# A change to a kernel

A Trainium2 kernel in raw Bass. Each change is traced through the code before it is run; then its result is given, and at the end why.

## The inputs

From the reference program:

~~~python
kernel_name = 'mk_audio_tower_d1_tok_audfeat256_r4_86b171'
~~~

The reference program's inputs, by name, type and shape:

~~~text
x: float32 [16, 750, 64]
L0_tok_score_proj: float32 [64, 1]
L0_attn_qkv_w: float32 [64, 192]
L0_attn_qkv_b: float32 [192]
L0_attn_proj_w: float32 [64, 64]
L0_attn_proj_b: float32 [64]
L0_attn_rpb_table: float32 [127, 8]
L0_ffn_Wq_pk: float32 [64, 512]
L0_ffn_pk_keys: float32 [2, 64, 8, 32]
L0_ffn_Wq: float32 [64, 512]
L0_ffn_keys_table: float32 [32768, 64]
L0_ffn_values_table: float32 [32768, 64]
L0_ffn_Wo: float32 [512, 64]
~~~

## The kernel

This version passes the check below. Parts that the changes do not touch are left out, as marked.

~~~python
BATCH, TOKENS, PICKED, DIM, HEADS = 16, 750, 375, 64, 8
TP = 125
NT = PICKED // TP
XT = TOKENS // TP
DH = DIM // HEADS
LAST_REL = 126
KEYS, KEY_DIM, TOPK = 64, 32, 16
CAND = sum(17 // (i + 1) for i in range(17))
PER_HEAD = KEYS * KEYS // 128
COMBOS = 4
TIE = 1e-37
SPAN = 100.0
# ... lines 13 to 17 left out
NC = COMBOS * len(SUMMED)
UNITS = len(FETCHED) * NT
LOCAL = [[h % 4 for h in FETCHED if h // 4 == g] for g in range(2)]
HELD = [sum(h // 4 == g for h in SUMMED) for g in range(2)]
ROW_STARTS = [sum(17 // (i + 1) for i in range(r)) for r in range(TOPK)]
UNIT = [(h, it) for h in FETCHED for it in range(NT)]
EARLY = 2
# ... lines 25 to 31 stand in the diff
    s += [("G", ("hot", t), 1.2) for t in range(XT)]
    s += [("T", ("pick", it), 1.31, ("hot", XT - 1)) for it in range(NT)] + [("A", ("h1",), .3)]
    s += norm_steps(1)
    s += [("T", ("v",), .65), ("A", ("v",), .3), ("V", ("v_lo",), .27)]
    for g in range(2):
        s += [("T", ("q", g), .63, ("v_lo",) if g == 0 else ("o1", 0, 1)), ("T", ("k", g), .63), ("A", ("q", g), .36, ("q", g)), ("A", ("k", g), .36, ("k", g)),
# ... lines 38 to 46 stand in the diff
                s += [("A", ("ptc", g, n - 1), .36, ("pt", g, n - 1))]
            if n < 12:
                s += [("A", ("p", g, n), .55, ("low", g, n))]
            if n:
                s += [("V", ("pt_lo", g, n - 1), .46, ("ptc", g, n - 1))]
        s += [("T", ("pv_end", g), 1.3, ("pt_lo", g, 11)), ("V", ("rz", g), .22)]
        s += [("V", (what, g, pair), .17 if what == "o1_sum" else .12) for what in ("o1_sum", "o1") for pair in range(2)]
    s += [("T", ("o1t",), .33), ("A", ("o1t",), .36), ("T", ("proj",), .65), ("V", ("h2",), .27)]
    s += norm_steps(2)
    return s
# ... lines 57 to 60 left out
def topk_steps(g):
    s = [("T", ("qpk", g, p), .63) for p in range(2)] + [("A", ("qpk", g, p), .36, ("qpk", g, p)) for p in range(2)]
    for it in range(NT):
        s += [("T", ("sim", g, it), .86, ("qpk", g, 1))] + [("A", ("sim", g, it), .48)]
    ordered = [2 * hh + q for hh in LOCAL[g] for q in range(2)]
    n = len(LOCAL[g])
    def first_half(it):
        return ([("V", ("max_a", g, it, q), .134, ("sim", g, it)) for q in range(8)] + [("V", ("idx_a", g, it, q), .203) for q in ordered] +
                [("V", ("cut_a", g, it, q), .195) for q in range(8)])
    s += first_half(0)
    kept = [q for q in range(8) if q // 2 not in LOCAL[g]]
    for it in range(NT):
        s += [("V", ("max_b", g, it, q), .134) for q in range(8)] + [("V", ("idx_b", g, it, q), .203) for q in ordered]
        s += [("V", ("cut_b", g, it, q), .195) for q in kept] + [("V", ("max_c", g, it), .46)]
        s += [("G", ("cand", g, it, i), .19) for i in range(7)]
        s += [("V", ("delta", g, it), .12, ("max_c", g, it)), ("V", ("row_key", g, it), .12), ("V", ("col_key", g, it), .1)]
        if it + 1 < NT:
            s += first_half(it + 1)
        s += [("V", ("cmax_a", g, it, q), .122, ("cand", g, it, 6)) for q in range(4)] + [("V", ("pos_a", g, it, q), .19) for q in LOCAL[g]]
        s += [("V", ("ccut_a", g, it, q), .182) for q in range(4)]
        s += [("V", ("cmax_b", g, it, q), .122) for q in range(4)] + [("V", ("pos_b", g, it, q), .19) for q in LOCAL[g]]
        s += [("V", ("ccut_b", g, it, q), .182) for q in range(4) if q not in LOCAL[g]] + [("V", ("cmax_c", g, it), .22)]
        s += [("V", (what, g, it), .11) for what in ("mid", "floor", "thr", "off1", "off0", "diff")]
        s += [("G", ("shift", g, it), .275 * HELD[g], ("off0", g, it)), ("G", ("clamp", g, it), .275 * HELD[g]), ("A", ("hi", g, it), .11 * HELD[g]),
              ("G", ("lo", g, it), .32 * HELD[g]), ("A", ("wexp", g, it), .25, ("diff", g, it))]
        whole, half = .07 + .267 * n, .07 + .15 * n
        s += [("V", ("row_ge", g, it), whole, ("diff", g, it)), ("V", ("row_mul", g, it), half), ("V", ("row_sum", g, it), whole), ("V", ("mark", g, it), .12),
              ("V", ("col_ge", g, it), whole), ("V", ("col_mul", g, it), half), ("V", ("col_sum", g, it), whole), ("V", ("index", g, it), .1)]
        s += [("V", ("zk", g, it), .15, ("wexp", g, it)), ("V", ("rzk", g, it), .1), ("V", ("wnorm", g, it), .1)]
    return s
# ... lines 91 to 102 left out
def unit_steps(n):
    s = [("G", ("rows", n, k), ROW_US, *((("rows", n, k - 1),) if k else ())) for k in range(TOPK)]
    for half in range(2):
        k0 = HALF * half
# ... lines 107 to 112 left out
FETCH_EARLY = [x for n in range(EARLY) for x in unit_steps(n)]
FETCH_LATE = [x for n in range(EARLY, UNITS) for x in unit_steps(n)]
FETCH = FETCH_EARLY + FETCH_LATE
FRONT = select_steps()
PARTS = [0] + [[step[1] for step in FRONT].index(("q", g)) for g in range(2)] + [len(FRONT)]
def front_part(i):
    return FRONT[PARTS[i]:PARTS[i + 1]]
# ... lines 120 to 130 left out
def needs(thread, name):
# ... lines 132 to 144 left out
    if thread == "back":
        if name[0] == "kvt" or (name[0] == "knt" and name[1] in FETCHED):
            h = name[1]
            bank = ("o2", h - 1) if h % 2 else ("acc", (h // 2 - 1) % 4)
            return [("back", bank, -(h == 0)), ("dense", ("kv_copy", SUMMED.index(h)), 0) if h in SUMMED else ("fetch", ("kvg", UNIT.index((h, NT - 1))), 0)]
        return {("keep_xn2",): [("back", ("q2", 3), -1)], ("keep_h2",): [("back", ("acc", 3), -1)], ("q2", 0): [("back", ("keep_xn2",), 0)],
                ("acc", 0): [("back", ("keep_h2",), 0)]}.get(name, [])
    if thread == "fetch":
        n, k = name[1], name[2] if len(name) > 2 else 0
        if name[0] == "rows" and k % HALF == 0:
            free = [("fetch", ("sum1", (n - 1) % UNITS, k // HALF), -(n == 0))]
            return free + [("top", ("index", UNIT[n][0] // 4, UNIT[n][1]), 0)] * (k == 0)
        if name[0] == "scale" and k == 0:
# ... lines 158 to 166 left out
def lanes_of(kind):
    lanes = [("combo", n // NC, combo_steps(n), max(8 * n - 14, 0), 8 * n - 4) for n in range(1, NC + (kind != "last"))]
    lanes += [("fetch", 0, FETCH_LATE, *FETCH_SLOTS[0])]
    if kind != "first":
        lanes += [("back", -1, head_steps(h), *BACK_SLOTS[h]) for h in (6, 7)]
    lanes += [("back", 0, BACK[:1], *KEEP_SLOTS[0]), ("back", 0, BACK[1:2], *KEEP_SLOTS[1])]
    lanes += [("back", 0, head_steps(h), *BACK_SLOTS[h]) for h in range(6)]
    lanes += [("top", 0, topk_steps(1), *TOP_SLOTS[1])]
    if kind != "last":
        lanes += [("front", 1, front_part(2), *FRONT_SLOTS[2])]
    if kind in ("first", "mid"):
        lanes += [("front", 2, front_part(0), *FRONT_SLOTS[0])]
    if kind != "last":
        lanes += [("top", 1, topk_steps(0), *TOP_SLOTS[0]), ("fetch", 1, FETCH_EARLY, *FETCH_SLOTS[1])]
    if kind in ("first", "mid"):
        lanes += [("front", 2, front_part(1), *FRONT_SLOTS[1])]
    return lanes
BACK_SLOTS = ((39, 66), (75, 98), (95, 107), (121, 131), (134, 165), (173, 191), (11, 40), (19, 29))
KEEP_SLOTS = ((38, 49), (40, 69))
FRONT_SLOTS = ((72, 73), (122, 191), (19, 75))
# ... lines 187 to 193 stand in the diff
        for engine, name, cost, *follows in steps:
            after_ = [own[f] for f in follows or [previous] if f in own] + [(t, f, batch + ahead) for t, f, ahead in needs(thread, name)]
            queue.setdefault((thread, engine), []).append((at, name, cost, after_, batch))
            own[name] = last_of[thread, name, batch] = (thread, engine, name, batch)
            previous = name
    while any(queue.values()):
        best = None
        for (thread, engine), steps in queue.items():
            if not steps:
                continue
            at, name, cost, after_, batch = steps[0]
            ends = [end.get(f if len(f) == 4 else last_of[f]) if len(f) == 4 or f in last_of else 0. for f in after_]
            if None not in ends:
                start = max(ends + [free[engine]])
                best = min(best or (1e9,), (start, at, thread, engine))
        start, at, thread, engine = best
        at, name, cost, after_, batch = queue[thread, engine].pop(0)
        free[engine] = start + cost
# ... lines 212 to 214 left out
def timeline_of(kind, told=None):
    lanes = lanes_of(kind)
# ... lines 217 to 219 left out
    for thread, batch, steps, first, last in lanes:
# ... lines 221 to 228 left out
    free = dict.fromkeys("TVAG", 0.)
# ... lines 230 to 258 left out
    while any(at_dense[e] < SLOTS for e in "TVA") or any(head[k] < len(queue[k]) for k in queue):
# ... lines 260 to 299 left out
        if best is None:
            waiting = [(max(r, free[e]), k, e) for e in "TVAG" for k in queue if k[1] == e and head[k] < len(queue[k]) and not (e == "A" and at_dense[e] % PER_HEAD == 2)
# ... lines 302 to 333 left out
        free[e] = done
# ... lines 335 to 337 left out
def build_kernel(nc, x, score_proj, qkv_w, qkv_b, proj_w, proj_b, rpb, wq_pk, pk_keys, wq, kv_table, wo, out):
# ... lines 339 to 342 left out
    ALU, ACT, AX = mybir.AluOpType, mybir.ActivationFunctionType, mybir.AxisListType
    with ExitStack() as ctx:
# ... lines 345 to 350 left out
        ident = sb("ident", [128, 128])
        ident16 = sb("ident16", [128, 128], F16)
        identb = sb("identb", [128, 128], BF16)
        flip = sb("flip", [127, 127])
# ... lines 355 to 366 left out
        hankel = sb("hankel", [TP, HEADS, 126])
# ... lines 368 to 375 left out
        q_hi, qT, k_hi, kT = (attn[:, 0:750].bitcast(F16)[:, i * PICKED:(i + 1) * PICKED] for i in range(4))
        prob = attn[0:TP, 750:1500].rearrange("p (n r) -> p n r", n=2)
        probT = attn[0:TP, 1500:2250].bitcast(F16).rearrange("p (n s r) -> p n s r", n=2, s=2)
# ... lines 379 to 388 left out
        low = sb("low", [TP, 2])
# ... lines 390 to 395 left out
        qpkT = sb("qpkT", [128, 2, PICKED])
        sims = sb("sims", [TP, NT, 4, 2, KEYS])
        parts = sb("parts", [TP, 2, NT, 2, max(HELD), 2, 2, KEYS // 2], F16)
        left = sb("left", [TP, 8, KEYS])
        top = sb("top", [TP, NT, 8, 17])
# ... lines 401 to 408 left out
        halves = sb("halves", [128, 2, PICKED], F16)
        weight = sb("weight", [128, 4, PICKED])
        kvT = sb("kvT", [128, 2, PICKED])
        kv = sb("kv", [TP, NT, 128])
        knT = sb("knT", [128, PICKED])
        q2T = sb("q2T", [128, PICKED])
        prob2 = sb("prob2", [TP, 2, PICKED])
# ... lines 416 to 434 left out
        row_consts = sb("row_consts", [TP, TOPK])
        col_consts = sb("col_consts", [TP, len(FETCHED), TOPK])
        row_index = sb("row_index", [TP, len(FETCHED), NT, TOPK], U32)
        picked_rows = sb("picked_rows", [TP, TOPK, 2 * DIM])
        wkn = sb("wkn", [TP, len(FETCHED), NT, TOPK])
        odd_sum = sb("odd_sum", [TP, 2 * DIM])
        kvg = sb("kvg", [TP, len(FETCHED), NT, 2 * DIM])
# ... lines 442 to 447 stand in the diff
        done["fetch", "V"], done["fetch", "A"] = sem("fetch_V"), sem("fetch_A")
        rows_landed = [sem("rows_landed0"), sem("rows_landed1")]
        combo_done = {e: sem(f"combo_{e}") for e in "TA"}
        pair_scores, pair_exps, pair_weights, pair_sums = sem("pair_scores"), sem("pair_exps"), sem("pair_weights"), sem("pair_sums")
        kv_copied = sem("kv_copied")
        x_loaded, stored = sem("x_loaded"), sem("stored")
        weights_loaded, bias_loaded, hankel_loaded = sem("weights_loaded"), sem("bias_loaded"), sem("hankel_loaded")
# ... lines 455 to 484 left out
        def part_of(gr, it, s):
            return parts[:, gr, it, :, 0:HELD[gr], :, s, :].rearrange("p g h q k -> p (h q) g k")
# ... lines 487 to 506 left out
        def run(eng, engine, steps, dense, flush, start=None):
# ... lines 508 to 521 left out
        def _(sp):
# ... lines 523 to 536 left out
            for k in range(2):
                for g in range(2):
                    sp.dma_start(w_qk[0:64, k, g, :, 0:DH], qkv[:, k, g]).then_inc(s, 16)
                    sp.dma_start(w_qk[64:65, k, g, :, 0:DH], qkvb[:, k, g]).then_inc(s, 16)
# ... lines 541 to 549 left out
            for h in range(HEADS):
                row = ext[h:h + 1, :]
                sp.dma_start(hankel[:, h, :], bass.AP(row.tensor, row.offset, [row.ap[0], [1, TP], [1, 126]])).then_inc(hankel_loaded, 16)
# ... lines 553 to 568 left out
        def _(pool):
# ... lines 570 to 634 left out
            CAND_ROWS = [(0, 1, 17), (1, 1, 8), (2, 1, 5), (3, 1, 4), (4, 1, 3), (5, 3, 2), (8, 9, 1)]
            def cand_(b, gr, it, r):
# ... lines 637 to 639 left out
                at = sum(a * c for _, a, c in CAND_ROWS[:r])
# ... lines 641 to 646 left out
                g.tensor_tensor(stat[:, 4, :], stat[:, 3, :], half[:, :], ALU.pow).then_inc(done["front", "G"], 1)
# ... lines 648 to 652 left out
                g.tensor_tensor(v, v, o, ALU.add).then_inc(done["top", "G"], 1)
# ... lines 654 to 656 left out
                g.tensor_scalar(v, v, -60000.0, None, ALU.max).then_inc(done["top", "G"], 1)
            def lo(b, gr, it):
                pool.wait_ge(*reached("top", "A", "hi", gr, it, b=b))
                g.tensor_tensor(part_of(gr, it, 1), quarters(gr, it), part_of(gr, it, 0), ALU.subtract).then_inc(tG, 1)
# ... lines 661 to 663 left out
                g.tensor_copy(xn2k[:, :], xn2[:, :]).then_inc(done["back", "G"], 1)
# ... lines 665 to 675 left out
                g.tensor_copy(result[:, :, :], h2[:, :, :]).then_inc(done["back", "G"], 1)
# ... lines 677 to 680 left out
        def _(pe):
            mm, tr = nc.tensor.matmul, nc.tensor.transpose
            fT, tT, bT = (done[thread, "T"] for thread in ("front", "top", "back"))
            pe.wait_ge(weights_loaded, N_WEIGHTS)
            pe.wait_ge(const_pool, CONSTS)
            mm(fa[0:HEADS, 0:127], rel_tab[:, :], flip[:, :], start=True, stop=True).then_inc(const_pe, 1)
            for q in range(2):
                for gr in range(2):
                    last = tr(fb[:, (q * 2 + gr) * 64:(q * 2 + gr) * 64 + 64], attn[0:64, q * 256 + gr * 128:q * 256 + gr * 128 + 128], ident[0:64, 0:64])
# ... lines 690 to 693 left out
            def rowbc(b):
                pe.wait_ge(*reached("front", "V", "score", b=b))
                after(pe, "top", "A", "sim", 0, 2, b=b - 1)
                for t in range(XT):
                    last = tr(fa2[t // 3][0:TP, t % 3 * TP:t % 3 * TP + TP], score[:, t:t + 1].broadcast_to([TP, TP]), ident[0:TP, 0:TP])
                last.then_inc(fT, 1)
            def pick(b, it):
                if it == 0:
                    pe.wait_ge(*reached("front", "G", "hot", XT - 1, b=b))
                for t in range(XT):
                    last = mm(fa[0:TP, it * DIM:it * DIM + DIM], hot[:, t, it * TP:it * TP + TP], xg[:, t, :], start=(t == 0), stop=(t == XT - 1))
                last.then_inc(fT, 1)
            def xnt(b, i):
                after_alone(pe, "front", "V", "xn", i, b=b)
                for it in range(NT):
                    last = tr(fb[0:64, it * TP:it * TP + TP], xn[:, it, :], ident[0:TP, 0:TP])
                last.then_inc(fT, 1)
            def v(b):
                pe.wait_ge(*reached("front", "A", "xnt", 1, b=b))
                for it in range(NT):
                    last = mm(fa[0:TP, it * DIM:it * DIM + DIM], xnT[:, it * TP:it * TP + TP], w_v[:, :], start=True, stop=True)
                last.then_inc(fT, 1)
            def qk_proj(which, bank):
                def f(b, gr):
                    if which == 0:
                        if gr == 0:
                            pe.wait_ge(*reached("front", "V", "v_lo", b=b))
                            after(pe, "top", "A", "sim", 0, 2, b=b - 1)
                        else:
                            pe.wait_ge(*reached("front", "V", "o1_sum", 0, 1, b=b))
                            after(pe, "top", "A", "sim", 1, 2, b=b - 1)
                    elif gr == 1:
                        pe.wait_ge(*reached("front", "V", "pt_lo", 0, 11, b=b))
                    mm(bank[:, 0:PICKED], w_qk[:, which, gr].rearrange("p h d -> p (h d)"), xnT[:, :], start=True, stop=True).then_inc(fT, 1)
                return f
            def pv(gr, n):
                hh, it = n // NT, n % NT
                at = 384 + it * 32 + hh % 2 * 2 * DH
                o = fa2[hh // 2][0:TP, at:at + 2 * DH]
                for jt in range(NT):
                    mm(o, probT[:, n % 2, 0, jt * TP:jt * TP + TP], vtok[:, jt, gr * 4 + hh].rearrange("p s d -> p (s d)"), start=(jt == 0), stop=(jt == NT - 1))
                for jt in range(NT):
                    last = mm(o[:, 0:DH], probT[:, n % 2, 1, jt * TP:jt * TP + TP], vtok[:, jt, gr * 4 + hh, 0, :], start=False, stop=True, skip_group_check=True)
                return last
            def qk(b, gr, n):
# ... lines 739 to 766 stand in the diff
                pv(gr, 10)
                pv(gr, 11).then_inc(fT, 1)
            def o1t(b):
                after_alone(pe, "front", "V", "o1", 1, 1, b=b)
                for it in range(NT):
                    last = tr(fb[0:64, it * TP:it * TP + TP], o1[:, it, :], ident[0:TP, 0:TP])
                last.then_inc(fT, 1)
            def proj(b):
                pe.wait_ge(*reached("front", "A", "o1t", b=b))
                for it in range(NT):
                    last = mm(fa[0:TP, it * DIM:it * DIM + DIM], xnT[:, it * TP:it * TP + TP], w_proj[:, :], start=True, stop=True)
                last.then_inc(fT, 1)
            def qpk(b, gr, p):
                if gr == 0:
                    pe.wait_ge(*reached("front", "A", "xnt", 2, b=b))
                elif p == 0:
# ... lines 783 to 786 left out
                mm(fa2[p][:, 0:PICKED], w_pk[:, col:col + 128], xn2[:, :], start=True, stop=True).then_inc(tT, 1)
            def sim(b, gr, it):
# ... lines 789 to 791 left out
                bank = fa2[it % 2]
                for q in range(2):
                    p = 1 - q
                    last = mm(bank[0:TP, q * 256:q * 256 + 256], qpkT[:, p, it * TP:it * TP + TP],
                              w_keys[:, p * 2 + gr].rearrange("p h k -> p (h k)"), start=True, stop=True)
                last.then_inc(tT, 1)
            def combo(b, n):
# ... lines 799 to 802 left out
                for it in range(NT):
                    own = parts[:, h // 4, it, :, n // COMBOS - HELD[0] * (h // 4)]
                    if gk == ah:
                        last = mm(combo_bank[:, it * TP:it * TP + TP], own[:, gk].rearrange("p q s k -> p (q s k)"), ident16[0:TP, 0:TP], start=True, stop=True)
                    else:
                        for q, g_ in ((0, gk), (1, ah)):
                            last = mm(combo_bank[64 * q:64 * q + 64, it * TP:it * TP + TP], own[:, g_, q].rearrange("p s k -> p (s k)"), ident16[0:TP, 0:TP], start=True, stop=True)
                last.then_inc(combo_done["T"], 1)
            def out_mm(b, u):
# ... lines 812 to 819 left out
                mm(kv_bank[:, 0:PICKED], t, weight[:, u % 4, :], start=(tile == 0), stop=(tile == PER_HEAD - 1)).then_inc(pair_sums, 1)
            def dense(b, u):
                if u % 8 == 0:
                    pe.wait_ge(combo_done["A"], b * NC + u // 8 + 1)
                mm(score_bank(u)[:, 0:PICKED], sel[:, u % 8, :], halves[:, u // 8 % 2, :], start=True, stop=True).then_inc(pair_scores, 1)
# ... lines 825 to 845 left out
            def knt(b, h):
                if h in SUMMED:
                    pe.wait_ge(*reached("back", "V", "kvn", h, b=b))
                else:
                    pe.wait_ge(*reached("fetch", "V", "kvg", UNIT.index((h, NT - 1)), b=b))
# ... lines 851 to 854 left out
            def q2(b, j):
                pe.wait_ge(*reached("back", "A", "knt", 2 * j, b=b))
                pe.wait_ge(*reached("back", "G", "keep_xn2", b=b))
                mm(back_bank[:, 0:PICKED], w_q2[:, j * 128:j * 128 + 128], xn2k[:, :], start=True, stop=True).then_inc(bT, 1)
# ... lines 859 to 902 left out
        def _(act):
            fA, tA, bA = (done[thread, "A"] for thread in ("front", "top", "back"))
            def copy(out, in_, s, scale=1.0):
                nc.scalar.activation(out, in_, ACT.Copy, scale=scale).then_inc(s, 1)
            act.wait_ge(const_pe, 2)
            act.wait_ge(zeroed, 2)
            for q in range(2):
                for gr in range(2):
                    for hh in range(4):
                        at = (q * 2 + gr) * 64
                        last = nc.scalar.activation(w_keys[32 * hh:32 * hh + 32, q * 2 + gr, hh, :], fb[32 * hh:32 * hh + 32, at:at + 64], ACT.Copy)
            last.then_inc(const_act, 1)
            act.wait_ge(const_pool, CONSTS)
            def eneg(b):
                act.wait_ge(*reached("front", "V", "score", b=b))
                after(act, "front", "V", "den", b=b - 1)
                nc.scalar.activation(eneg_, score, ACT.Exp, scale=-1.0).then_inc(fA, 1)
            def h1_(b):
                act.wait_ge(*reached("front", "T", "pick", NT - 1, b=b))
                after(act, "front", "V", "h2", b=b - 1)
                copy(h1[:, :, :], fa[0:TP, 0:NT * DIM].rearrange("p (t f) -> p t f", t=NT), fA)
            def xnt(b, i):
# ... lines 925 to 930 left out
                copy((xnT[0:64, :], xn2[:, :])[i - 1], fb[0:64, 0:PICKED], fA)
            def v(b):
                act.wait_ge(*reached("front", "T", "v", b=b))
                after(act, "front", "T", "pv_end", 1, b=b - 1)
                copy(vtok[:, :, :, 0, :].rearrange("p t h d -> p (t h) d"), fa[0:TP, 0:NT * DIM].rearrange("p (n d) -> p n d", d=DH), fA)
            def q(b, gr):
                act.wait_ge(*reached("front", "T", "q", gr, b=b))
                copy(q_hi, fa[:, 0:PICKED], fA)
            def k(b, gr):
                act.wait_ge(*reached("front", "T", "k", gr, b=b))
                copy(k_hi, fb[:, 0:PICKED], fA)
            def p(b, gr, n):
                act.wait_ge(*reached("front", "V", "low", gr, n, b=b))
                if n >= 2:
# ... lines 945 to 956 stand in the diff
            def qpk(b, gr, p):
                act.wait_ge(*reached("top", "T", "qpk", gr, p, b=b))
                copy(qpkT[:, p, :], fa2[p][:, 0:PICKED], tA)
            def sim(b, gr, it):
                act.wait_ge(*reached("top", "T", "sim", gr, it, b=b))
                after(act, "top", "G", "lo", 1 - gr, it, b=b - (gr == 0))
                copy(sims[:, it].rearrange("p h q k -> p q h k"), fa2[it % 2][0:TP, :].rearrange("p (q h k) -> p q h k", q=2, h=4), tA)
            def hi(b, gr, it):
                act.wait_ge(*reached("top", "G", "clamp", gr, it, b=b))
                wait(act, combo_done["T"], (b - 1) * NC + COMBOS * sum(h < 4 * gr + 4 for h in SUMMED))
                copy(part_of(gr, it, 0), quarters(gr, it), tA)
            def wexp(b, gr, it):
                act.wait_ge(*reached("top", "V", "diff", gr, it, b=b))
                heads = slice(4 * it, 4 * it + 4)
                nc.scalar.activation(wke[:, gr, heads], wk[:, heads, :], ACT.Exp, bias=shift[0:TP, :]).then_inc(tA, 1)
            def combo(b, n):
                wait(act, combo_done["T"], b * NC + n + 1)
                wait(act, pair_scores, b * SLOTS + 8 * (n - 1))
                copy(halves[:, n % 2, :], combo_bank[:, 0:PICKED], combo_done["A"])
            def dense(b, u):
                if u % PER_HEAD == 2 and u > 2:
                    kv_copy(b, u // PER_HEAD - 1)
                elif u == 2 and (not isinstance(b, int) or b > 0):
                    kv_copy(b - 1, len(SUMMED) - 1)
                act.wait_ge(pair_scores, b * SLOTS + u + 1)
                nc.scalar.activation(weight[:, u % 4, :], score_bank(u)[:, 0:PICKED], ACT.Exp, bias=shift[:, :]).then_inc(pair_exps, 1)
            def kv_copy(b, i):
# ... lines 984 to 989 left out
                copy(kvT[:, i % 2, :], kv_bank[:, 0:PICKED], kv_copied)
            def flush(b):
                kv_copy(b, len(SUMMED) - 1)
            def scale(b, n, k):
# ... lines 994 to 998 left out
                copy(picked_rows[:, k, :], picked_rows[:, k, :], done["fetch", "A"], scale=wkn[:, FETCHED.index(h), it, k:k + 1])
# ... lines 1000 to 1006 left out
            def p2(b, h, r):
                act.wait_ge(*reached("back", "V", "low2", h, r, b=b))
                for it, at, n in (((0, 0, TP), (1, TP, 2 * TP)) if r == 0 else ((2, 0, 3 * TP),)):
                    last = nc.scalar.activation(prob2[:, r, at:at + n], back_bank[0:TP, at:at + n], ACT.Exp, bias=low2[:, it:it + 1], scale=-1.0,
                                                accum_out=z2[:, it:it + 1])
# ... lines 1012 to 1024 left out
        def _(dve):
            V = nc.vector
            fV, tV, bV = (done[thread, "V"] for thread in ("front", "top", "back"))
# ... lines 1028 to 1030 left out
            V.tensor_copy(ext0, fa[0:HEADS, 0:1]).then_inc(const_dve0, 1)
            dve.wait_ge(const_dve0, 1)
            V.tensor_scalar(ext[:, 123:250], fa[0:HEADS, 0:127], ext0, -1.0, ALU.subtract, ALU.mult).then_inc(const_dve, 2)
            dve.wait_ge(weights_loaded, N_WEIGHTS)
            for k, factor in enumerate((DH ** -0.5, -1.0)):
                first = w_qk[:, k, :, :, 0:DH].rearrange("p g h d -> p (g h) d")
                for copy_ in (1, 2):
                    V.tensor_scalar(w_qk[:, k, :, :, copy_ * DH:copy_ * DH + DH].rearrange("p g h d -> p (g h) d"), first, factor, None, ALU.mult).then_inc(heads_scaled, 1)
# ... lines 1039 to 1042 left out
            for k, rows_ in enumerate((2, 1)):
                V.tensor_reduce(is_lo[:, k:k + 1], ident[:, :].rearrange("p (h d) -> p h d", h=4)[:, :, rows_ * DH:rows_ * DH + DH], AX.XY, ALU.add).then_inc(split_ready, 1)
            dve.wait_ge(split_ready, 2)
            def score_(b):
                dve.wait_ge(*reached("front", "G", "score_mul", b=b))
                after(dve, "front", "T", "rowbc", b=b - 1)
                V.tensor_reduce(score, xw[:, :, :], AX.X, ALU.add).then_inc(fV, 1)
            def den_(b):
                dve.wait_ge(*reached("front", "A", "eneg", b=b))
                V.tensor_scalar(den, eneg, 1.0, None, ALU.add).then_inc(fV, 1)
            def gate_(b):
                dve.wait_ge(*reached("front", "V", "den", b=b))
                V.reciprocal(gate, den).then_inc(fV, 1)
            def rank_(b, t, part):
# ... lines 1057 to 1060 left out
                at, lag = part * 375, (5 - t) * TP
                V.scalar_tensor_tensor(out=junk[:, at:at + 375], in0=fa2[part][0:TP, 0:375], scalar=score[:, t:t + 1],
                                       in1=ties[:, lag + at:lag + at + 375], op0=ALU.subtract, op1=ALU.is_gt,
                                       accum_out=rank2[:, part * 6 + t:part * 6 + t + 1]).then_inc(fV, 1)
            rank2 = small[:, 42:54]
            def ranks(b):
                dve.wait_ge(*reached("front", "V", "rank", XT - 1, 1, b=b))
                V.tensor_tensor(rank, rank2[:, 0:6], rank2[:, 6:12], ALU.add).then_inc(fV, 1)
            def rows(i):
                return (h1, h2)[i - 1]
            def sum_(b, i):
# ... lines 1072 to 1075 left out
                V.tensor_reduce(stat[:, 0, :], rows(i)[:, :, :], AX.X, ALU.add).then_inc(fV, 1)
            def mean(b, i):
                dve.wait_ge(*reached("front", "V", "sum", i, b=b))
                V.tensor_scalar(stat[:, 1, :], stat[:, 0, :], 1.0 / DIM, None, ALU.mult).then_inc(fV, 1)
            def wide(ap):
                return ap.unsqueeze(2).broadcast_to([TP, NT, DIM])
            def cen_(b, i):
                dve.wait_ge(*reached("front", "V", "mean", i, b=b))
                V.tensor_tensor(cen[:, :, :], rows(i)[:, :, :], wide(stat[:, 1, :]), ALU.subtract).then_inc(fV, 1)
            def var(b, i):
                dve.wait_ge(*reached("front", "G", "sq", i, b=b))
                V.tensor_reduce(stat[:, 2, :], sq[:, :, :], AX.X, ALU.add).then_inc(fV, 1)
            def veps(b, i):
                dve.wait_ge(*reached("front", "V", "var", i, b=b))
                V.tensor_scalar(stat[:, 3, :], stat[:, 2, :], 1.0 / DIM, 1e-5, ALU.mult, ALU.add).then_inc(fV, 1)
            def xn_(b, i):
                dve.wait_ge(*reached("front", "G", "rstd", i, b=b))
                after(dve, "front", "T", "xnt", 3 - i, b=b - (i == 1))
                V.tensor_tensor(xn[:, :, :], cen[:, :, :], wide(stat[:, 4, :]), ALU.mult).then_inc(fV, 1)
            def split(which, bank, hi_, out_):
                def f(b, gr):
                    dve.wait_ge(*reached("front", "A", which, gr, b=b))
                    V.scalar_tensor_tensor(out=out_, in0=hi_, scalar=is_lo[:, "qk".index(which):"qk".index(which) + 1], in1=bank[:, 0:PICKED],
                                           op0=ALU.mult, op1=ALU.subtract).then_inc(fV, 1)
# ... lines 1100 to 1106 stand in the diff
            def v_lo(b):
                dve.wait_ge(*reached("front", "A", "v", b=b))
                V.tensor_tensor(vtok[:, :, :, 1, :].rearrange("p t h d -> p (t h) d"), fa[0:TP, 0:NT * DIM].rearrange("p (n d) -> p n d", d=DH),
# ... lines 1110 to 1116 stand in the diff
                parts = fa2[pair][0:TP, 384:480].rearrange("p (n s d) -> p n d s", s=2, d=DH)
                V.tensor_reduce(o1_whole[:, pair].rearrange("p t h d -> p (t h) d"), parts, AX.X, ALU.add).then_inc(fV, 1)
            def o1_(b, gr, pair):
                dve.wait_ge(*reached("front", "V", "o1_sum", gr, pair, b=b))
                dve.wait_ge(*reached("front", "V", "rz", gr, b=b))
                after(dve, "front", "T", "o1t", b=b - 1)
                at = gr * 32 + pair * 2 * DH
                V.tensor_tensor(o1[:, :, at:at + 2 * DH].rearrange("p t (h d) -> p t h d", h=2), o1_whole[:, pair],
                                rz[:, gr * 12:gr * 12 + 12].rearrange("p (t h) -> p t h", t=NT)[:, :, 2 * pair:2 * pair + 2].unsqueeze(3).broadcast_to([TP, NT, 2, DH]),
                                ALU.mult).then_inc(fV, 1)
            def h2_(b):
                dve.wait_ge(*reached("front", "T", "proj", b=b))
                after(dve, "back", "G", "keep_h2", b=b - 1)
                V.tensor_tensor(h2[:, :, :], h1[:, :, :], fa[0:TP, 0:NT * DIM].rearrange("p (t f) -> p t f", t=NT), ALU.add).then_inc(fV, 1)
# ... lines 1131 to 1136 left out
            def idx_a(b, gr, it, q):
                at = 2 * LOCAL[gr].index(q // 2) + q % 2
                if at == 0:
                    after_alone(dve, "top", "V", "max_a", gr, it, 7, b=b)
                V.max_index(order_u[:, at, 1:9], top[:, it, q, 0:8], group(gr, it, q)).then_inc(tV, 1)
            def idx_b(b, gr, it, q):
                at = 2 * LOCAL[gr].index(q // 2) + q % 2
                if at == 0:
                    after_alone(dve, "top", "V", "max_b", gr, it, 7, b=b)
                V.max_index(order_u[:, at, 9:17], top[:, it, q, 8:16], left[:, q, :]).then_inc(tV, 1)
            def pos_a(b, gr, it, q):
                at = LOCAL[gr].index(q)
                if at == 0:
                    after_alone(dve, "top", "V", "cmax_a", gr, it, 3, b=b)
                V.max_index(pos_u[:, at, 0:8], best[:, it, q, 0:8], cand[:, q, :]).then_inc(tV, 1)
            def pos_b(b, gr, it, q):
                at = LOCAL[gr].index(q)
                if at == 0:
                    after_alone(dve, "top", "V", "cmax_b", gr, it, 3, b=b)
                V.max_index(pos_u[:, at, 8:16], best[:, it, q, 8:16], cand[:, q, :]).then_inc(tV, 1)
# ... lines 1157 to 1168 left out
            def max_c(b, gr, it):
                dve.wait_ge(*reached("top", "V", "cut_b", gr, it, 5, b=b))
                V.tensor_reduce(top[:, it, 0:6, 16:17].rearrange("p q o -> p (q o)"), left[:, 0:6, :], AX.X, ALU.max).then_inc(tV, 1)
# ... lines 1172 to 1187 left out
            def cmax_c(b, gr, it):
                dve.wait_ge(*reached("top", "V", "ccut_b", gr, it, 2, b=b))
                V.tensor_reduce(best[:, it, 0:3, 16:17].rearrange("p h o -> p (h o)"), cand[:, 0:3, :], AX.X, ALU.max).then_inc(tV, 1)
# ... lines 1191 to 1206 left out
            def off0(b, gr, it):
                dve.wait_ge(*reached("top", "V", "thr", gr, it, b=b))
                V.tensor_tensor(off[:, heads_of(it), 1], top2[:, heads_of(it), 0, 0], cut[:, 2, heads_of(it)], ALU.subtract).then_inc(tV, 1)
# ... lines 1210 to 1218 left out
            def delta_(b, gr, it):
                n = len(LOCAL[gr])
                dve.wait_ge(*reached("top", "V", "idx_b", gr, it, 2 * LOCAL[gr][-1] + 1, b=b))
                V.tensor_tensor(delta[:, 0:n].rearrange("p n q k -> p (n q) k"), order_u[:, 0:2 * n, 1:1 + TOPK], order_u[:, 0:2 * n, 0:TOPK],
                                ALU.subtract).then_inc(tV, 1)
# ... lines 1224 to 1237 left out
            def row_sum(b, gr, it):
                dve.wait_ge(*reached("top", "V", "row_mul", gr, it, b=b))
                V.tensor_reduce(sums[:, 0:len(LOCAL[gr])], grid(gr), AX.X, ALU.add).then_inc(tV, 1)
# ... lines 1241 to 1250 left out
            def col_sum(b, gr, it):
                dve.wait_ge(*reached("top", "V", "col_mul", gr, it, b=b))
                V.tensor_reduce(sums[:, 0:len(LOCAL[gr])], grid(gr), AX.X, ALU.add).then_inc(tV, 1)
# ... lines 1254 to 1257 left out
            def diff(b, gr, it):
                dve.wait_ge(*reached("top", "V", "thr", gr, it, b=b))
                V.tensor_tensor(wk[:, heads_of(it), :], best2[:, heads_of(it), 0:16], cut[:, 2, heads_of(it)].unsqueeze(2).broadcast_to([TP, 4, TOPK]),
                                ALU.subtract).then_inc(tV, 1)
            def zk_(b, gr, it):
                dve.wait_ge(*reached("top", "A", "wexp", gr, it, b=b))
                V.tensor_reduce(zk[:, heads_of(it)], wke[:, gr, heads_of(it)], AX.X, ALU.add).then_inc(tV, 1)
# ... lines 1265 to 1268 left out
            def wnorm(b, gr, it):
                dve.wait_ge(*reached("top", "V", "rzk", gr, it, b=b))
                hh = 4 * it + LOCAL[gr][0]
                after(dve, "fetch", "A", "scale", UNIT.index((4 * gr + LOCAL[gr][0], it)), TOPK - 1, b=b - 1)
                V.tensor_scalar(wkn[:, gr, it, :], wke[:, gr, hh, :], rzk[:, gr, hh:hh + 1], None, ALU.mult).then_inc(tV, 1)
            def sum4(b, n, half):
                k = HALF * half
                dve.wait_ge(*reached("fetch", "A", "scale", n, k + HALF - 1, b=b))
                V.tensor_tensor(picked_rows[:, k:k + 4, :], picked_rows[:, k:k + 4, :], picked_rows[:, k + 4:k + 8, :], ALU.add).then_inc(done["fetch", "V"], 1)
            def sum2(b, n, half):
                k = HALF * half
                dve.wait_ge(*reached("fetch", "V", "sum4", n, half, b=b))
                V.tensor_tensor(picked_rows[:, k:k + 2, :], picked_rows[:, k:k + 2, :], picked_rows[:, k + 2:k + 4, :], ALU.add).then_inc(done["fetch", "V"], 1)
            def sum1(b, n, half):
                h, it = UNIT[n]
                k = HALF * half
                dve.wait_ge(*reached("fetch", "V", "sum2", n, half, b=b))
                if half == 0 and it == 0:
                    after(dve, "back", "T", "pv2", h, b=b - 1)
                V.tensor_tensor(odd_sum[:, :] if half else kvg[:, FETCHED.index(h), it, :], picked_rows[:, k, :], picked_rows[:, k + 1, :], ALU.add).then_inc(done["fetch", "V"], 1)
            def kvg_(b, n):
                h, it = UNIT[n]
                i = FETCHED.index(h)
                dve.wait_ge(*reached("fetch", "V", "sum1", n, 1, b=b))
                V.tensor_tensor(kvg[:, i, it, :], kvg[:, i, it, :], odd_sum[:, :], ALU.add).then_inc(done["fetch", "V"], 1)
# ... lines 1294 to 1304 left out
            def low2_(b, h, r):
                dve.wait_ge(*reached("back", "T", "qk2", h, r, b=b))
                if r == 0:
                    V.tensor_reduce(low2[:, 0:1], back_bank[0:TP, 0:TP], AX.X, ALU.min)
                    V.tensor_reduce(low2[:, 1:2], back_bank[0:TP, TP:3 * TP], AX.X, ALU.min).then_inc(bV, 1)
                else:
                    V.tensor_reduce(low2[:, 2:3], back_bank[0:TP, 0:3 * TP], AX.X, ALU.min).then_inc(bV, 1)
# ... lines 1312 to 1361 left out
~~~

## The check

Each version is built for the chip and then run in the instruction-level simulator with its race detector on. The run must end, and the outputs must be finite and agree with the reference within bounds. A version can fail by a data race, a semaphore race, a deadlock, NaN or inf, wrong values, a read of memory that it has not written, or a refusal by the build. The simulator fills memory that was never written with NaN and refuses most reads of bytes that still belong to an earlier tile. The race detector takes semaphore waits and drains, with what follows from them, as order. Queue order serves between TensorE's matmuls and transposes, except in the row-tile case below; on another engine it does not order a compute instruction's write after an earlier compute instruction's read, whatever the distance. It also counts as data races, when nothing orders them, two engines on one PSUM bank and 32-partition quadrant, reads included; two matmuls from different row tiles of one tiling mode into one bank and quadrant; and two Pool instructions in which different Q7 cores both read or both write the same 16 partitions, the cores being counted from each operand's start partition. A wait on an engine's compute instruction covers its earlier compute instructions. Most reads of SBUF or PSUM bytes last written under another tensor's name are refused, padding included.

## Change 1, to the kernel above

~~~diff
--- before.py
+++ after.py
@@ -25,7 +25,8 @@
 HALF = TOPK // 2
 def last_unit(g):
     return max(n for n in range(UNITS) if UNIT[n][0] // 4 == g)
-def select_steps():
+def select_steps(deep=False):
+    back = 2 if deep else 1
     s = [("G", ("score_mul",), 1.), ("V", ("score",), .5), ("A", ("eneg",), .25), ("T", ("rowbc",), .66, ("score",)),
          ("V", ("den",), .1, ("eneg",)), ("V", ("gate",), .1), ("G", ("xg",), .8)]
     s += [("V", ("rank", t, part), .53, ("rowbc",)) for t in range(XT) for part in range(2)] + [("V", ("ranks",), .1)]
@@ -38,9 +39,10 @@
               ("V", ("q", g), .51, ("q", g)), ("V", ("k", g), .51, ("k", g))]
         for n in range(13):
             if n < 12:
-                s += [("T", ("qk", g, n), (.4, .4, .16)[n % NT] + (.65 if n > 1 else 0.), *((("p", g, n - 1), ("pt_lo", g, n - 2)) if n else (("k", g),)))]
+                free = [("k", g)] if n < back else [("p", g, n - 1)] * (not deep) + [("pt_lo", g, n - 2)]
+                s += [("T", ("qk", g, n), (.4, .4, .16)[n % NT] + (.65 if n > 1 else 0.), *free)]
             if n:
-                s += [("T", ("pt", g, n - 1), .33, ("p", g, n - 1), ("pt_lo", g, n - 2))]
+                s += [("T", ("pt", g, n - 1), .33, ("p", g, n - 1), ("pt_lo", g, n - 1 - back))]
             if n < 12:
                 s += [("V", ("low", g, n), .46, ("qk", g, n))]
             if n:
@@ -187,7 +189,8 @@
 TOP_SLOTS = ((76, 191), (0, 59))
 FETCH_SLOTS = ((6, 138), (124, 188))
 def prologue_order():
-    lanes = [("front", 0, FRONT), ("top", 0, topk_steps(0)), ("front", 1, front_part(0)), ("front", 1, front_part(1)), ("fetch", 0, FETCH_EARLY)]
+    deep = select_steps(deep=True)
+    lanes = [("front", 0, deep), ("top", 0, topk_steps(0)), ("front", 1, front_part(0)), ("front", 1, deep[PARTS[1]:PARTS[2]]), ("fetch", 0, FETCH_EARLY)]
     queue, last_of, end, free, line = {}, {}, {}, dict.fromkeys("TVAG", 0.), []
     for at, (thread, batch, steps) in enumerate(lanes):
         previous, own = None, {}
@@ -442,6 +445,12 @@
         banks = [ctx.enter_context(nc.psum_tensor(f"bank{i}", [128, 512], F32)) for i in range(8)]
         s_bank, kv_bank, fa, fb, combo_bank, back_bank = banks[0:3], banks[3], banks[4], banks[5], banks[6], banks[7]
         fa2 = [fa, fb]
+        def in_prologue(b, gr):
+            return b == 0 or (b == 1 and gr == 0)
+        def qk_bank(b, gr, n):
+            return s_bank[0] if in_prologue(b, gr) and n % 2 else fa
+        def pt_bank(b, gr, n):
+            return s_bank[1] if in_prologue(b, gr) and n % 2 else fb
         def score_bank(u):
             return s_bank[u % 3]
         done = {(t, e): sem(f"{t}_{e}") for t in ("front", "top", "back") for e in "TVAG"}
@@ -739,28 +748,29 @@
                 hh, it = n // NT, n % NT
                 if n == 0:
                     pe.wait_ge(*reached("front", "V", "k", gr, b=b))
-                else:
+                elif not in_prologue(b, gr):
                     pe.wait_ge(*reached("front", "A", "p", gr, n - 1, b=b))
                 if n >= 2:
                     pe.wait_ge(*reached("front", "V", "pt_lo", gr, n - 2, b=b))
                     pv(gr, n - 2)
+                bank = qk_bank(b, gr, n)
                 k0 = 32 * hh
                 if b == gr == n == 0:
                     pe.wait_ge(hankel_loaded, 16 * HEADS)
-                last = mm(fa[0:TP, 0:PICKED], qT[k0:k0 + 3 * DH, it * TP:it * TP + TP], kT[k0:k0 + 3 * DH, :], start=True, stop=True)
+                last = mm(bank[0:TP, 0:PICKED], qT[k0:k0 + 3 * DH, it * TP:it * TP + TP], kT[k0:k0 + 3 * DH, :], start=True, stop=True)
                 if it == 0:
-                    last = mm(fa[0:TP, 249:375], flip[0:TP, 2:127], hankel[:, gr * 4 + hh, :], start=False, stop=True, skip_group_check=True)
+                    last = mm(bank[0:TP, 249:375], flip[0:TP, 2:127], hankel[:, gr * 4 + hh, :], start=False, stop=True, skip_group_check=True)
                 elif it == 1:
-                    last = mm(fa[0:TP, 374:375], flip[0:TP, 2:127], hankel[:, gr * 4 + hh, 0:1], start=False, stop=True, skip_group_check=True)
+                    last = mm(bank[0:TP, 374:375], flip[0:TP, 2:127], hankel[:, gr * 4 + hh, 0:1], start=False, stop=True, skip_group_check=True)
                 last.then_inc(fT, 1)
             def pt(b, gr, n):
                 pe.wait_ge(*reached("front", "A", "p", gr, n, b=b))
                 if n == 0:
                     pe.wait_ge(*reached("front", "V", "k", gr, b=b))
-                else:
+                elif not in_prologue(b, gr):
                     pe.wait_ge(*reached("front", "V", "pt_lo", gr, n - 1, b=b))
                 for jt in range(NT):
-                    last = tr(fb[0:TP, jt * TP:jt * TP + TP], prob[:, n % 2, jt * TP:jt * TP + TP], ident[0:TP, 0:TP])
+                    last = tr(pt_bank(b, gr, n)[0:TP, jt * TP:jt * TP + TP], prob[:, n % 2, jt * TP:jt * TP + TP], ident[0:TP, 0:TP])
                 last.then_inc(fT, 1)
             def pv_end(b, gr):
                 pe.wait_ge(*reached("front", "V", "pt_lo", gr, 11, b=b))
@@ -945,12 +955,12 @@
                     act.wait_ge(*reached("front", "T", "pt", gr, n - 2, b=b))
                 hh, it = n // NT, n % NT
                 z = zsum[:, gr * 12 + it * 4 + hh:gr * 12 + it * 4 + hh + 1]
-                nc.scalar.activation(prob[:, n % 2, :], fa[0:TP, 0:PICKED], ACT.Exp, bias=low[:, n % 2:n % 2 + 1], scale=-1.0, accum_out=z).then_inc(fA, 1)
+                nc.scalar.activation(prob[:, n % 2, :], qk_bank(b, gr, n)[0:TP, 0:PICKED], ACT.Exp, bias=low[:, n % 2:n % 2 + 1], scale=-1.0, accum_out=z).then_inc(fA, 1)
             def ptc(b, gr, n):
                 act.wait_ge(*reached("front", "T", "pt", gr, n, b=b))
                 if n >= 2:
                     act.wait_ge(*reached("front", "T", "qk", gr, n, b=b))
-                copy(probT[:, n % 2, 0, :], fb[0:TP, 0:PICKED], fA)
+                copy(probT[:, n % 2, 0, :], pt_bank(b, gr, n)[0:TP, 0:PICKED], fA)
             def o1t(b):
                 act.wait_ge(*reached("front", "T", "o1t", b=b))
                 copy(xnT[0:64, :], fb[0:64, 0:PICKED], fA)
@@ -1100,7 +1110,7 @@
                 return f
             def low_(b, gr, n):
                 dve.wait_ge(*reached("front", "T", "qk", gr, n, b=b))
-                V.tensor_reduce(low[:, n % 2:n % 2 + 1], fa[0:TP, 0:PICKED], AX.X, ALU.min).then_inc(fV, 1)
+                V.tensor_reduce(low[:, n % 2:n % 2 + 1], qk_bank(b, gr, n)[0:TP, 0:PICKED], AX.X, ALU.min).then_inc(fV, 1)
             def rz_(b, gr):
                 dve.wait_ge(*reached("front", "A", "p", gr, 11, b=b))
                 V.reciprocal(rz[:, gr * 12:gr * 12 + 12], zsum[:, gr * 12:gr * 12 + 12]).then_inc(fV, 1)
@@ -1110,7 +1120,7 @@
                                 vtok[:, :, :, 0, :].rearrange("p t h d -> p (t h) d"), ALU.subtract).then_inc(fV, 1)
             def pt_lo(b, gr, n):
                 dve.wait_ge(*reached("front", "A", "ptc", gr, n, b=b))
-                V.tensor_tensor(probT[:, n % 2, 1, :], fb[0:TP, 0:PICKED], probT[:, n % 2, 0, :], ALU.subtract).then_inc(fV, 1)
+                V.tensor_tensor(probT[:, n % 2, 1, :], pt_bank(b, gr, n)[0:TP, 0:PICKED], probT[:, n % 2, 0, :], ALU.subtract).then_inc(fV, 1)
             def o1_sum(b, gr, pair):
                 dve.wait_ge(*reached("front", "T", "pv_end", gr, b=b))
                 after(dve, "front", "V", "o1", 1 - gr, pair, b=b - (gr == 0))
~~~

### Trace

1. The hunks in order.
 - `select_steps(deep=False)`: adds `back`, 2 when deep.
 - Step lists: the deep `qk` lists `pt_lo(n-2)` and drops `p(n-1)`; `pt` follows `pt_lo(n-1-back)`.
 - `prologue_order`: deep steps for batch 0 and for batch 1 group 0.
 - Bank helpers: `qk_bank` is `s_bank[0]` for odd n in the prologue, otherwise `fa`; `pt_bank` is `s_bank[1]` for odd n, otherwise `fb`.
 - TensorE `qk` and `pt`: the waits on `p(n-1)` and `pt_lo(n-1)` are dropped in the prologue; outputs go to the helpers' banks.
 - ScalarE `p`, `ptc` and VectorE `low_`, `pt_lo`: they read the helpers' banks.

2. Banks by trip, prologue, one group of 12. `qk` 0, 2, 4, ... use `fa`; 1, 3, 5, ... use `s_bank[0]`. `pt` 0, 2, 4, ... use `fb`; odd ones use `s_bank[1]`. All four readers call the same helper with the same n, so writer and reader agree. The extra hankel matmuls also go to `bank`, so for it = 0 and it = 1 the accumulation stays in the bank where the first matmul had `start=True`. Shapes stay [125, 375] fp32, 1500 bytes, within a 2 KiB bank. No SBUF is added.

3. Engine orders from the step list, for n = 2 and n = 3. TensorE: `qk(2)`, `pt(1)`, `qk(3)`, `pt(2)`. ScalarE: `ptc(1)`, `p(2)`, `ptc(2)`, `p(3)`. VectorE: `low(2)`, `pt_lo(1)`, `low(3)`, `pt_lo(2)`. The scheduler pops each `(thread, engine)` list from its front, so these relative orders hold whatever else is interleaved.

4. Is reuse of the `qk` bank itself ordered? `qk(2)` overwrites `fa` after `p(0)` and `low(0)` read it. It waits for `pt_lo(0)`, which waits for `ptc(0)`, which waits for `pt(0)`, which waits for `p(0)`; `p(0)` waits for `low(0)`. `qk(3)` over `qk(1)` in `s_bank[0]` closes by the same chain through `pt_lo(1)`.

5. Is reuse of the `pt` bank ordered now that the wait on `pt_lo(n-1)` is gone? `pt(2)` writes `fb`, last read by `pt_lo(0)`. `qk(2)` already waited for `pt_lo(0)` and stands before `pt(2)` on TensorE. For n = 11, `qk(11)` waited for `pt_lo(9)`, the last reader of `s_bank[1]`. This closes.

6. SBUF rings of two. `prob[:, n % 2]`: `p(n)` waits for `pt(n-2)`. `probT[:, n % 2]`: `ptc(n)` waits for `qk(n)`, whose body contains `pv(n-2)`, the last reader. `low[:, n % 2]`: `low(n)` waits for `qk(n)`, hence for `pt_lo(n-2)` and through it for `p(n-2)`. All three close on those printed waits.

7. `qk` also issues `pv(gr, n - 2)`, and its destination is not changed: `o = fa2[hh // 2][0:TP, at:at + 2 * DH]` with `at = 384 + ...`. So `pv(0)` to `pv(5)` write columns 384 and up of `fa`, and `pv(6)` to `pv(11)` those of `fb`. These columns share the banks of `qk` and `pt` data. In the kernel above, the wait for `p(n-1)` stood in front of `pv(n-2)`, so `fa` was idle. Question: what keeps ScalarE and VectorE off `fa` at that point now?

8. n = 2: `pv(0)` writes `fa`. The live trip n-1 = 1 is in `s_bank[0]`, so `p(1)` and `low(1)` touch another bank. `p(0)` is ordered as in step 4. No conflict here.

9. n = 3: `pv(1)` has hh = 0, so it writes `fa[0:125, 400:416]` when it = 1: at = 384 + 32 = 416, hence columns 416 to 431 (the first figure is wrong; 416 is right). The live trip n-1 = 2 is even, so `qk_bank` gives `fa`, and `p(2)` reads `fa[0:TP, 0:PICKED]` on ScalarE. The only wait in front of `pv(1)` in `qk(3)` is `reached("front", "V", "pt_lo", gr, n - 2)`, that is `pt_lo(1)`.

10. Does `pt_lo(1)` imply that `p(2)` has finished? `pt_lo(1)` waits for `ptc(1)`. On ScalarE `p(2)` comes after `ptc(1)`, so the count for `ptc(1)` does not include it. `low(2)` does precede `pt_lo(1)` on VectorE, so that read is covered; `p(2)` is not. `p(2)` itself needs only `low(2)` and `pt(0)`.

11. Could another wait order them? `pt(2)` waits for `p(2)`, but it stands after `qk(3)` on TensorE. `pt(1)`, before it, waits only for `p(1)`. In the other direction, nothing printed in `p(2)` waits for `pv(1)`: its waits are on `low(2)` and `pt(0)`, both before `qk(3)`. So `pv(1)` on TensorE and `p(2)` on ScalarE are unordered on one bank and the same quadrants. The Trainium skill's PSUM page says that a TensorE write and a ScalarE read on one bank and quadrant collide even at disjoint columns, and that the hardware does not arbitrate. The check counts this as a data race.

12. Other trips. n = 5: `pv(3)`, hh = 1, `fa`, against `p(4)` in `fa`. n = 7: `pv(5)`, hh = 1, `fa`, against `p(6)` in `fa`. Both have the same missing order. n = 9: `pv(7)`, hh = 2, writes `fb`; `pt(8)` is issued after `qk(9)`, and `fb`'s previous transpose `pt(6)` is finished through `pt_lo(6)`, which VectorE runs before `pt_lo(7)`. That trip is clean. `pv_end` waits for `pt_lo(11)`, so the last trip closes too.

13. Row tiles: `qk` reads rows at `k0 = 32 * hh`, so hh = 0 and hh = 1 differ in row tile. `qk(2)` and `qk(3)` land in `fa` and `s_bank[0]`; `qk(4)` into `fa` follows a completed `qk(2)` by step 4. No row-tile conflict arises.

14. Deadlock: `qk(3)` needs `pt_lo(1)`, which needs `ptc(1)`, then `pt(1)`, then `p(1)`, all issued earlier on their queues. `ptc(2)` needs `qk(2)`. No cycle appears. The dropped waits only loosen the order.

15. `s_bank` against the dense scores: `dense` writes `score_bank(u)`, and the last prologue uses of `s_bank[0]` and `s_bank[1]` are `p(11)` and `pt_lo(11)`. `pv_end` on TensorE waits for `pt_lo(11)`, so later dense matmuls follow. The exact place where dense work starts is left out, and the verdict does not rest on it.

16. Weighing. The bank helpers and rings are sound, but moving `qk` to two banks left `pv` on `fa`, and the removed `p(n-1)` wait was what guarded it. The first meeting is batch 0, group 0, n = 3: `pv(1)` against `p(2)`. The missing order follows from the queue orders and holds on every schedule that keeps them. The forecast is a data race by PSUM bank conflict, ahead of any wrong value.

Verdict before the run: it fails with a data race (chance of passing: 5 in 100).

### Result

The version failed with a data race.

~~~text
PsumBankConflict: PSUM bank conflict (core 0): PE WRITE(bank4) and the earlier Activation READ(bank4) both use PSUM bank 4, partitions 0-31, and nothing orders them: the earlier instruction is Activation instruction #27 and engine PE is only synchronized with Activation instructions through #26.
Prior Instruction I-30882 : ACT Activation wait:S[front_T]>=11 out=[dt.float32@attn_set+750:[[2250, 125], [1, 375]], dt.float32@zsum_set+8:[[24, 125], [1, 1]]] in=[dt.float32@bank4_set:[[512, 125], [1, 375]], dt.float32@low_set:[[2, 125], [1, 1]], -1, 0] func=ActivationFunctionType.Exp  update:S[front_A]++1
Current Instruction I-7158 :  PE Matmult wait:S[front_V]>=30 out=[dt.float32@bank4_set+416:[[512, 125], [1, 16]]] in=[dt.float16@vtok_set:[[384, 125], [1, 16]], dt.float16@attn_set+3750:[[4500, 125], [1, 125]]] start_tensor_calc=True stop_tensor_calc=False tile_size=(128, 128) tile_position=(0, 0) 
~~~

## Trying a fix

Steps 9 to 11 found it: the PE write at bank4+416, 16 columns, is `pv(1)`; Activation #27 is `p(2)` reading `fa`; `front_V` >= 30 brings PE only to #26. `s_bank[1]`, already released through `pt_lo(n-2)`, can hold pair 0 without restoring the wait.

~~~diff
--- before.py
+++ after.py
@@ -452,4 +452,6 @@
         def pt_bank(b, gr, n):
             return s_bank[1] if in_prologue(b, gr) and n % 2 else fb
+        def pv_bank(b, gr, pair):
+            return s_bank[1] if in_prologue(b, gr) and pair == 0 else fa2[pair]
         def score_bank(u):
             return s_bank[u % 3]
@@ -736,8 +738,8 @@
                     mm(bank[:, 0:PICKED], w_qk[:, which, gr].rearrange("p h d -> p (h d)"), xnT[:, :], start=True, stop=True).then_inc(fT, 1)
                 return f
-            def pv(gr, n):
+            def pv(b, gr, n):
                 hh, it = n // NT, n % NT
                 at = 384 + it * 32 + hh % 2 * 2 * DH
-                o = fa2[hh // 2][0:TP, at:at + 2 * DH]
+                o = pv_bank(b, gr, hh // 2)[0:TP, at:at + 2 * DH]
                 for jt in range(NT):
                     mm(o, probT[:, n % 2, 0, jt * TP:jt * TP + TP], vtok[:, jt, gr * 4 + hh].rearrange("p s d -> p (s d)"), start=(jt == 0), stop=(jt == NT - 1))
@@ -753,5 +755,5 @@
                 if n >= 2:
                     pe.wait_ge(*reached("front", "V", "pt_lo", gr, n - 2, b=b))
-                    pv(gr, n - 2)
+                    pv(b, gr, n - 2)
                 bank = qk_bank(b, gr, n)
                 k0 = 32 * hh
@@ -775,6 +777,6 @@
             def pv_end(b, gr):
                 pe.wait_ge(*reached("front", "V", "pt_lo", gr, 11, b=b))
-                pv(gr, 10)
-                pv(gr, 11).then_inc(fT, 1)
+                pv(b, gr, 10)
+                pv(b, gr, 11).then_inc(fT, 1)
             def o1t(b):
                 after_alone(pe, "front", "V", "o1", 1, 1, b=b)
@@ -830,4 +832,6 @@
                 mm(kv_bank[:, 0:PICKED], t, weight[:, u % 4, :], start=(tile == 0), stop=(tile == PER_HEAD - 1)).then_inc(pair_sums, 1)
             def dense(b, u):
+                if b == 0 and u == 1:
+                    pe.wait_ge(*reached("front", "V", "o1_sum", 0, 1, b=1))
                 if u % 8 == 0:
                     pe.wait_ge(combo_done["A"], b * NC + u // 8 + 1)
@@ -1125,5 +1129,5 @@
                 dve.wait_ge(*reached("front", "T", "pv_end", gr, b=b))
                 after(dve, "front", "V", "o1", 1 - gr, pair, b=b - (gr == 0))
-                parts = fa2[pair][0:TP, 384:480].rearrange("p (n s d) -> p n d s", s=2, d=DH)
+                parts = pv_bank(b, gr, pair)[0:TP, 384:480].rearrange("p (n s d) -> p n d s", s=2, d=DH)
                 V.tensor_reduce(o1_whole[:, pair].rearrange("p t h d -> p (t h) d"), parts, AX.X, ALU.add).then_inc(fV, 1)
             def o1_(b, gr, pair):
~~~

At `qk(n)` every reader of `s_bank[1]` up to trip n-2 has finished, and `pt(n-1)` comes later on TensorE, so `pv` meets no reader there. Columns 384 to 479 clear the 375 data columns. The new risk is `o1_sum` of batch 1 reading `s_bank[1]` while dense u = 1 overwrites it; the added wait covers that. Left-out dense scheduling is the main remaining doubt, so a pass is likely. Chance of passing: 86 in 100.

The patched version passed the check.

The run confirms that the conflict is gone; the patched version was not run on a chip. The patch cures the fault: `pv` shares no bank with a pending `p`, and the alternating banks and dropped waits all stay. The wait added in `dense` was not tested alone; it answers a hazard that rests on left-out scheduling, so it may be spare, and it ties the first batch's `dense` u = 1 to `o1_sum`.

## Why change 1 failed

The rule is in the message and in the Trainium skill's PSUM page: a bank and quadrant count as one place, so disjoint columns give no protection. Before the change, the wait `reached("front", "A", "p", gr, n - 1, b=b)` in front of `pv(gr, n - 2)` protected `fa`. If the two accesses overlap in time on a chip, it raises `PSUM_COLLISION` and the reader mostly gets wrong data (not run).

The trace in hindsight. The forecast before the run was right, by the true cause; steps 9 and 10 decided it. Step 9 first wrote "`fa[0:125, 400:416]`"; the true slice is 416:432, as it corrected itself there. Step 12's further pairs, `pv(3)` with `p(4)` and `pv(5)` with `p(6)`, recount correctly but were not reported; the patched version has neither conflict, as `pv` leaves `fa` in the prologue. Step 15 holds for the failing version, but in the patched one `o1_sum` becomes a later reader of `s_bank[1]`, so `pv_end` no longer covers the last use. Where dense work starts stays left out, and the pass settles that order for the simulator only, with the added wait in place.

To carry over. When a wait is dropped because its own operand moved to a second PSUM bank, list every instruction issued after that wait and check which bank and quadrants each one reads or writes, since accesses by two engines to one bank and quadrant that nothing orders conflict even at disjoint columns.
